# A change to a kernel

A Trainium2 kernel in raw Bass. Each change is traced through the code before it is run; then its result is given, and at the end why.

## The inputs

From the reference program:

~~~python
kernel_name = 'mk_sandwich_d1_jaxref_r8_e312d3'
~~~

The reference program's inputs, by name, type and shape:

~~~text
L0_attn_x: float32 [16, 256, 128]
L0_attn_W_qkv: float32 [128, 384]
L0_attn_b_qkv: float32 [384]
L0_attn_W_out: float32 [128, 128]
L0_attn_b_out: float32 [128]
L0_ffn_Wfc_s: float32 [128, 512]
L0_ffn_bfc_s: float32 [512]
L0_ffn_Wproj_s: float32 [512, 128]
L0_ffn_bproj_s: float32 [128]
L0_ffn_Wr: float32 [128, 8]
L0_ffn_Wfc: float32 [8, 128, 512]
L0_ffn_bfc: float32 [8, 512]
L0_ffn_Wproj: float32 [8, 512, 128]
L0_ffn_bproj: float32 [8, 128]
~~~

## The kernel

This version passes the check below. Parts that the changes do not touch are left out, as marked.

~~~python
import struct
from contextlib import ExitStack
import concourse.bass as bass
from concourse import mybir
ALU = mybir.AluOpType
ACT = mybir.ActivationFunctionType
F32 = mybir.dt.float32
BF16 = mybir.dt.bfloat16
F32R = mybir.dt.float32r
I32 = mybir.dt.int32
U32 = mybir.dt.uint32
AX_X = mybir.AxisListType.X
P = 128
D = 128
H, E = 16, 8
L = 256
TILES = 4
STEP = TILES * P
HID = 512
CH = HID // P
NE = 8
BLK = 256
FEAT_EPS = 1e-4
DEN_EPS = 1e-6
LN_EPS = 1e-5
def bf16_parts(value):
    parts = []
    for _ in range(3):
        bits = struct.unpack("<I", struct.pack("<f", value))[0] & 0xFFFF0000
        parts.append(struct.unpack("<f", struct.pack("<I", bits))[0])
        value -= parts[-1]
    return parts
def sandwich_kernel(nc, x, w_qkv, b_qkv, w_out, b_out, wfc_s, bfc_s, wproj_s, bproj_s, wr, wfc, bfc, wproj,
# ... lines 34 to 36 left out
    TOKENS = x_rows.shape[0]
    NS = TOKENS // STEP
    NT = TOKENS // P
    PAIRS = 2 * TOKENS
    NB = PAIRS // BLK + NE - 1
    SPARE = NB - PAIRS // BLK
    EARLY = -(-(PAIRS - 2 * STEP - NE * (BLK - 1)) // BLK)
    LIST = TOKENS + BLK
    ROW = D + 1
    WROW = HID + CH * D + CH + D
    B1_AT = HID + CH * D
    B2_AT = B1_AT + CH
    PADS = NE + SPARE
    NBUF = 6
    CLOSED = 2 * NBUF - 1
    CLOSES_AT = 3 * NBUF - 1
    assert NE <= CLOSED + 1 <= CLOSES_AT <= EARLY
    lists = nc.dram_tensor("expert_lists", [NE * LIST + SPARE * BLK, ROW], F32).ap()
    results = nc.dram_tensor("expert_results", [PAIRS + PADS * BLK, D], F32).ap()
    packed = nc.dram_tensor("packed_weights", [NE, P, WROW], F32).ap()
    with ExitStack() as ctx:
        def sb(name, shape, dt=F32):
            return ctx.enter_context(nc.sbuf_tensor(name, shape, dt))
        def bank(name, shape, dt=F32):
            return ctx.enter_context(nc.psum_tensor(name, shape, dt))
        def sem(name):
            return ctx.enter_context(nc.semaphore(name))
# ... lines 64 to 66 left out
        before = sb("before", [P, P], BF16)
# ... lines 68 to 81 left out
        def early(*shape):
            size = 1
            for n in shape:
                size *= n
            part = shared[:, taken[0]:taken[0] + size]
            taken[0] += size
            if len(shape) == 2:
                return part.rearrange("p (a b) -> p a b", a=shape[0])
            if len(shape) == 3:
                return part.rearrange("p (a b c) -> p a b c", a=shape[0], b=shape[1])
            return part
# ... lines 93 to 100 left out
        NBIAS = NE * CH + CH
# ... lines 102 to 113 left out
        X = sb("X", [P, NT, D])
        SH = sb("SH", [P, NT, D])
        bst = sb("bst", [P, 3, TILES, 6])
        mv = sb("mv", [P, 3, TILES, 2])
        ve = sb("ve", [P, 3, TILES])
        rstd = sb("rstd", [P, 3, TILES])
        neg_mean = sb("neg_mean", [P, 3, TILES])
        shift = sb("shift", [P, 3, TILES])
# ... lines 122 to 128 left out
        KV = sb("KV", [P, E, STEP])
        KC = early(STEP)
# ... lines 131 to 134 left out
        Z = sb("Z", [P, E, STEP])
# ... lines 136 to 176 left out
        wb = [kvz[n // 3][:, (n % 3) * WROW:(n % 3 + 1) * WROW] for n in range(NBUF)]
        xb = [sb(f"xb{n}", [P, 2, ROW]) for n in range(NBUF)]
        x_hi = [sb(f"x_hi{n}", [P, BLK], F32R) for n in range(2)]
        x_lo = [sb(f"x_lo{n}", [P, BLK], F32R) for n in range(2)]
        hb = [hs[:].rearrange("p c (n t) -> p n c t", n=2)[:, n] for n in range(2)]
        yb = [sb(f"yb{n}", [P, 2, D]) for n in range(NBUF)]
        yrow = [sb(f"yrow{n}", [P, 2, 1], I32) for n in range(NBUF)]
        Y = [w.rearrange("p (n t k d) -> p n t k d", t=TILES, k=2, d=D) for w in kvz]
        PER_Y = Y[0].shape[1]
        bT = bank("bT", [P, STEP])
        bA = bank("bA", [P, STEP])
        bB = bank("bB", [P, STEP])
        bV = [bank(f"bV{n}", [P, STEP]) for n in range(2)]
        bO = bank("bO", [P, STEP])
        bS = bank("bS", [P, STEP])
        bH = bank("bH", [P, STEP])
        ps_den, ps_lg, ps_rank = bB[:, 0:TILES * H], bS[:, 64:64 + TILES * NE], bS[:, 128:128 + TILES * NE]
        blk_t = [bT[:, 0:BLK], bH[:, 0:BLK]]
        blk_h = [[bA, bB], [bV[0], bV[1]]]
        blk_y = [bO, bS]
        fin_bank = [bT, bB, bV[0], bV[1], bO, bS, bH, bA]
        names = """waited x_first x_second x_rest w_first w_rest bias_in rows_in b2_in bias_parts packed_w packed_b
            consts setup_pe setup_dve
            ln0_mv ln0_rstd xn_ready t0_done xnt_ready q_mm k_mm v_mm q_read qk_read vdup_ready qk_ready k1_ready
            vt_done kv_prod kc_ready kv_sum p_ready den_done den_inv rden_ready exp_done qn_ready z_ready z1_ready out_done
            ln1_st ln1_mv ve0_ready ve1_ready ve2_ready pow0_done pow1_done pow2_done ln1_rstd attn_ready x1_ready ln2_st ln2_mv ln2_rstd ln0_st
            xn2_ready rows_ready t2_done xt2_ready
            fc_done w1s_hi w1s_lo xt2_rest xt2_lo gelu_done sh_done sh_read
            lg_done lg_read top_ready idx_ready hot_ready hot_both chosen_ready rank_done acc_red acc_ready
            place_ready placed_ready pos_ready scattered
            pads_ready spare_in cnt_done cnt_read tab table_ready ends_ready tails_in
            blk_tp blk_xhi blk_whi blk_wlo blk_tr blk_fc blk_gelu blk_mm2 blk_yr
            half_mm2 half_yr diag_ready
            gate_exp gate_w fin_zero fin_sh fin_sum fin_st fin_mv fin_ve fin_pow fin_shift fin_n fin_done out_stored""".split()
        s = {n: sem(n) for n in names}
        wb_in = [sem(f"wb_in{n}") for n in range(NBUF)]
        xb_in = [sem(f"xb_in{n}") for n in range(NBUF)]
        blk_scat = [sem(f"blk_scat{n}") for n in range(NBUF)]
        y_in = [sem(f"y_in{n}") for n in range(NS)]
        block = ctx.enter_context(nc.Block())
        def alone(eng):
            eng.sem_inc(s["waited"], 1)
        def over_blocks(eng, step, extra=0, first=1):
            def one(b, n, t):
                step(b, n, lambda k: t - (k > n))
            for b in range(first * NBUF):
                one(b, b % NBUF, b // NBUF)
            with eng.Fori(first, NB // NBUF) as t:
                for n in range(NBUF):
                    one(t * NBUF + n, n, t)
            for b in range(NB - NB % NBUF, NB + extra):
                one(b, b % NBUF, b // NBUF)
        def Xt(st, j):
            if isinstance(st, int):
                return X[:, TILES * st + j, :]
            return X[:, bass.ds(TILES * st + j, 1), :].rearrange("p o d -> p (o d)")
        def all_iterations(eng, iteration):
            iteration(0, True, False, True, False)
            iteration(1, True, True, True, False)
            iteration(2, True, True, True, True)
            with eng.Fori(3, NS - 1) as i:
                iteration(i, True, True, True, True)
            iteration(NS - 1, True, True, False, True)
            iteration(NS, False, True, False, True)
            iteration(NS + 1, False, False, False, True)
        def from_on(b, first):
            return not isinstance(b, int) or b >= first
        def store(sp, g):
            sp.wait_ge(s["fin_done"], g + 1)
            sp.dma_start(out_rows[g * STEP:(g + 1) * STEP, :].rearrange("(t p) d -> p t d", p=P),
                         SH[:, TILES * g:TILES * (g + 1)]).then_inc(s["out_stored"], 16)
        @block.sync
        def _(sp):
            def xt(a, b):
                return x_rows[a * P:b * P, :].rearrange("(t p) d -> p t d", p=P)
            sp.dma_start(X[:, 0:TILES, :], xt(0, TILES)).then_inc(s["x_first"], 16)
            n = NE * CH
            sp.dma_start(bias_rows[0:n, :], bfc.rearrange("e (c p) -> (e c) p", p=P)).then_inc(s["bias_in"], 16)
            sp.dma_start(bias_rows[n:n + CH, :], bfc_s.rearrange("(c p) -> c p", p=P)).then_inc(s["bias_in"], 16)
            sp.dma_start(X[:, TILES:2 * TILES, :], xt(TILES, 2 * TILES)).then_inc(s["x_second"], 16)
            sp.wait_ge(s["consts"], 1)
            for k, src in enumerate((b_qkv[2 * D:3 * D], b_out, bproj_s)):
                sp.dma_start(bias_raw[0:96:32, k],
                             src.rearrange("(o d) -> o d", o=1).broadcast_to([3, D])).then_inc(s["rows_in"], 16)
            sp.dma_start(wr_sb[:], wr).then_inc(s["w_rest"], 16)
            sp.dma_start(w1s_sb[:], wfc_s).then_inc(s["w_rest"], 16)
            sp.dma_start(w2s_sb[:], wproj_s.rearrange("(c p) n -> p c n", p=P)).then_inc(s["w_rest"], 16)
            sp.dma_start(X[:, 2 * TILES:NT, :], xt(2 * TILES, NT)).then_inc(s["x_rest"], 16)
            sp.dma_start(b12[:, :, CH:CH + D], bproj.rearrange("(o e) d -> o e d", o=1).broadcast_to([P, NE, D])
                         ).then_inc(s["b2_in"], 16)
            for e in range(NE):
                sp.dma_start(packed[e, :, 0:HID], wfc[e]).then_inc(s["packed_w"], 16)
                sp.dma_start(packed[e, :, HID:B1_AT].rearrange("p (c n) -> p c n", c=CH),
                             wproj[e].rearrange("(c p) n -> p c n", p=P)).then_inc(s["packed_w"], 16)
            sp.wait_ge(s["b2_in"], 16)
            sp.wait_ge(s["setup_dve"], 4)
            sp.dma_start(packed[:, :, B1_AT:WROW].rearrange("e p n -> p e n"), b12[:]).then_inc(s["packed_b"], 16)
            sp.wait_ge(s["pads_ready"], 2)
            sp.dma_start(lists[NE * LIST:, :].rearrange("(c p) n -> p c n", p=P),
                         pads[:, NE:PADS, :, :].rearrange("p a c n -> p (a c) n")).then_inc(s["spare_in"], 16)
            sp.wait_ge(s["spare_in"], 16)
            sp.wait_ge(s["table_ready"], 1)
            sp.wait_ge(s["packed_w"], 16 * 2 * NE)
            sp.wait_ge(s["packed_b"], 16)
            def close_list(e):
                if e == 0:
                    sp.wait_ge(s["ends_ready"], 1)
                at = sp.value_load(ends[0:1, e:e + 1], min_val=e * LIST, max_val=e * LIST + TOKENS)
                sp.dma_start(lists[bass.ds(at, BLK), :].rearrange("(c p) n -> p c n", p=P),
                             pads[:, e, :, :]).then_inc(s["tails_in"], 16)
            def lists_closed():
                sp.wait_ge(s["tails_in"], 16 * NE)
                sp.wait_ge(s["scattered"], 16 * 2 * NT)
                sp.wait_ge(s["table_ready"], 2)
# ... lines 291 to 323 left out
        def _(pool):
# ... lines 325 to 345 left out
            g.affine_select(out=before[:], in_=before[:], compare_op=ALU.is_gt, fill=0.0, base=0,
                            pattern=[[1, P]], channel_multiplier=-1).then_inc(s["consts"], 1)
            def inv_std(which, count):
                pool.wait_ge(s[f"ln{which}_mv"], count)
                g.tensor_tensor(ve[:, which], mv[:, which, :, 1], ln_eps[:], ALU.add)
                g.tensor_tensor(neg_mean[:, which], mv[:, which, :, 0], minus_one[:], ALU.mult
                                ).then_inc(s[f"ve{which}_ready"], 1)
                pool.wait_ge(s[f"ve{which}_ready"], count)
                g.tensor_tensor(rstd[:, which], ve[:, which], neg_half[:], ALU.pow
                                ).then_inc(s[f"pow{which}_done"], 1)
                pool.wait_ge(s[f"pow{which}_done"], count)
                g.tensor_tensor(shift[:, which], neg_mean[:, which], rstd[:, which], ALU.mult
                                ).then_inc(s[f"ln{which}_rstd"], 1)
            pool.wait_ge(s["consts"], 3)
            inv_std(0, 1)
# ... lines 361 to 369 left out
            def fill_pads():
                for k in range(0, PADS, 3):
                    ins = g.memset(pads[:, k:k + 3], 0.0)
                ins.then_inc(s["pads_ready"], 1)
                pool.wait_ge(s["pads_ready"], 1)
                g.iota(pads[:].bitcast(I32)[:, :, :, D:ROW], [[BLK, PADS], [P, 2], [0, 1]], base=PAIRS,
                       channel_multiplier=1).then_inc(s["pads_ready"], 1)
            def scatters(i, first, last):
                if first == 0:
                    pool.wait_ge(s["pos_ready"], i - 1)
                    pool.wait_ge(s["rows_ready"], i - 1)
                    alone(pool)
                for m in range(first, last):
                    g.indirect_dma_start(
                        out=lists, out_offset=bass.IndirectOffsetOnAxis(ap=pos[:, m:m + 1], axis=0),
                        in_=rows[:, m // TILES, m % TILES, :], in_offset=None).then_inc(s["scattered"], 16)
            def iteration(i, head, tail, nxt, routed):
                cuts = [0, 2, 4, 5, 2 * TILES] if tail and routed and not head else None
                if cuts:
# ... lines 389 to 404 left out
                if head:
                    pool.wait_ge(s["kv_sum"], 4 * i + 1)
                    pool.wait_ge(s["qn_ready"], i + 1)
                    if from_on(i, 1):
                        pool.wait_ge(s["out_done"], i)
                    g.tensor_tensor(Z[:, 1], KV[:, 1], qn[:], ALU.mult).then_inc(s["z1_ready"], 1)
                if cuts:
                    scatters(i, cuts[3], cuts[4])
# ... lines 413 to 430 left out
            for n in range(NS):
                m = n % 3
                pool.wait_ge(s["fin_mv"], n + 1)
                g.tensor_tensor(ve[:, m], mv[:, m, :, 1], ln_eps[:], ALU.add)
                g.tensor_tensor(neg_mean[:, m], mv[:, m, :, 0], minus_one[:], ALU.mult).then_inc(s["fin_ve"], 1)
                if n >= 3:
                    pool.wait_ge(s["fin_n"], n - 2)
                pool.wait_ge(s["fin_ve"], n + 1)
                g.tensor_tensor(rstd[:, m], ve[:, m], neg_half[:], ALU.pow).then_inc(s["fin_pow"], 1)
                pool.wait_ge(s["fin_pow"], n + 1)
                g.tensor_tensor(shift[:, m], neg_mean[:, m], rstd[:, m], ALU.mult).then_inc(s["fin_shift"], 1)
        @block.scalar
        def _(act):
            a = nc.scalar
            act.dma_start(wqkv_raw[:], w_qkv).then_inc(s["w_first"], 16)
            act.dma_start(bqkv_raw[:], b_qkv.rearrange("(c p) -> c p", p=P)).then_inc(s["bias_in"], 16)
            act.dma_start(wout_sb[:], w_out).then_inc(s["w_first"], 16)
            act.wait_ge(s["consts"], 2)
            a.activation(warm[:], one8[:], ACT.Exp)
            act.wait_ge(s["consts"], 3)
            a.activation(neg_ident[:], ident[:], ACT.Copy, scale=-1.0)
            def normal(which, dst, src, ready, count):
                act.wait_ge(s[f"ln{which}_rstd"], count)
                for j in range(TILES):
                    ins = a.activation(dst(j), src(j), ACT.Identity, bias=shift[:, which, j:j + 1],
                                       scale=rstd[:, which, j:j + 1])
                ins.then_inc(s[ready], 1)
            def ln0_apply(st, again):
                if again:
                    act.wait_ge(s["t0_done"], st)
                normal(0, lambda j: xn[:, j], lambda j: Xt(st, j), "xn_ready", st + 1)
            def rows_to_project(st, again):
                act.wait_ge(s["t0_done"], st + 1)
                if again:
                    act.wait_ge(s["v_mm"], st)
                a.activation(xn_t[:], bT[:], ACT.Copy).then_inc(s["xnt_ready"], 1)
            def qk_maps(st, again):
                act.wait_ge(s["q_mm"], st + 1)
                if again:
                    act.wait_ge(s["qk_ready"], st)
                a.activation(e_qk[:, 0], bA[:], ACT.Exp, bias=bq_scaled[:], scale=E ** -0.5)
                a.activation(r_qk[:, 0], bA[:], ACT.Relu, bias=bq_scaled[:],
                             scale=E ** -0.5).then_inc(s["q_read"], 1)
                act.wait_ge(s["k_mm"], st + 1)
                a.activation(e_qk[:, 1], bB[:], ACT.Exp, bias=bk_col[:])
                a.activation(r_qk[:, 1], bB[:], ACT.Relu, bias=bk_col[:]).then_inc(s["qk_read"], 1)
            def v_twice(st, again):
                act.wait_ge(s["v_mm"], st + 1)
                if again:
                    act.wait_ge(s["vt_done"], E * st)
                v = bA[:].rearrange("p (t d) -> p t d", t=TILES)
                a.activation(vdup[:, :, 0:D], v, ACT.Copy)
                a.activation(vdup[:, :, D:2 * D], v, ACT.Copy).then_inc(s["vdup_ready"], 1)
# ... lines 484 to 487 left out
            v_twice(0, False)
            act.wait_ge(s["w_rest"], 48)
            a.activation(w1s_hi[:], w1s_sb[:], ACT.Copy).then_inc(s["w1s_hi"], 1)
            def gelus(st, first, last):
                for c in range(first, last):
                    act.wait_ge(s["fc_done"], CH * st + c + 1)
                    a.activation(hs[:, c], bH[:], ACT.Gelu_apprx_tanh,
                                 bias=bias_cols[:, NE * CH + c:NE * CH + c + 1]).then_inc(s["gelu_done"], 1)
            def shared_out(st):
                act.wait_ge(s["sh_done"], st + 1)
                a.activation(SH[:, bass.ds(TILES * st, TILES), :], bA[:].rearrange("p (t d) -> p t d", t=TILES),
                             ACT.Copy).then_inc(s["sh_read"], 1)
            def rows_of(i):
                act.wait_ge(s["xn2_ready"], i - 1)
                if from_on(i, 3):
                    act.wait_ge(s["scattered"], 16 * 2 * TILES * (i - 2))
                for k in range(2):
                    a.activation(rows[:, k, :, 0:D], xn2[:], ACT.Copy)
                dst = dest[:, i - 2] if isinstance(i, int) else \
                    dest[:, bass.ds(i - 2, 1)].rearrange("p o k t -> p (o k) t")
                a.activation(rows[:].bitcast(I32)[:, :, :, D:ROW].rearrange("p k t o -> p k (t o)"), dst, ACT.Copy
                             ).then_inc(s["rows_ready"], 1)
            def iteration(i, head, tail, nxt, routed):
                if head:
                    act.wait_ge(s["qk_ready"], i + 1)
                    if from_on(i, 1):
                        act.wait_ge(s["kc_ready"], i)
                    a.activation(k1[:], qk0[:, 1], ACT.Copy, bias=FEAT_EPS).then_inc(s["k1_ready"], 1)
                if routed and not head and not tail:
                    rows_of(i)
                    act.wait_ge(s["idx_ready"], NS)
                    a.activation(gates[:, 1], gap[:], ACT.Exp).then_inc(s["gate_exp"], 1)
                    routed = False
                if routed and (head or tail):
                    if from_on(i, 3):
                        act.wait_ge(s["fc_done"], CH * (i - 2))
                    act.wait_ge(s["xt2_rest"], i - 1)
                    a.activation(xt2_lo[:], bT[:], ACT.Copy).then_inc(s["xt2_lo"], 1)
                if routed and not head:
                    rows_of(i)
                if routed:
                    gelus(i - 2, 0, 2)
                if nxt:
                    ln0_apply(i + 1, True)
                if routed and head:
                    gelus(i - 2, 2, 3)
                if tail:
                    if from_on(i, 2):
                        act.wait_ge(s["x1_ready"], i - 1)
                    normal(1, lambda j: attn[:, j], lambda j: bO[:, j * D:(j + 1) * D], "attn_ready", i)
                if head:
                    act.wait_ge(s["den_inv"], i + 1)
                    if from_on(i, 1):
                        act.wait_ge(s["exp_done"], i)
                    a.activation(rden8[:], rden[:].unsqueeze(2).broadcast_to([P, TILES, E, H]), ACT.Copy
                                 ).then_inc(s["rden_ready"], 1)
                if nxt:
                    rows_to_project(i + 1, True)
                if routed:
                    gelus(i - 2, 3 if head else 2, 4)
                    if head:
                        rows_of(i)
                    shared_out(i - 2)
                if nxt:
                    qk_maps(i + 1, True)
                if nxt:
                    v_twice(i + 1, True)
                if tail:
                    if from_on(i, 2):
                        act.wait_ge(s["t2_done"], i - 1)
                        act.wait_ge(s["rows_ready"], i - 1)
                    normal(2, lambda j: xn2[:, j], lambda j: Xt(i - 1, j), "xn2_ready", i)
                if tail:
                    act.wait_ge(s["t2_done"], i)
                    if from_on(i, 2):
                        act.wait_ge(s["fc_done"], CH * (i - 1))
                    a.activation(xt2_hi[:], bT[:], ACT.Copy)
                    a.activation(xt2[:], bT[:], ACT.Copy).then_inc(s["xt2_ready"], 1)
            all_iterations(act, iteration)
            def step(b, n, turn):
                if not isinstance(b, int) or b < NB:
                    act.wait_ge(wb_in[n], 16 * turn(0) + 16)
                    if from_on(b, 2):
                        act.wait_ge(s["blk_fc"], b - 1)
# ... lines 572 to 584 left out
            def shared_in(g):
                act.wait_ge(s["fin_zero"], g + 1)
                a.activation(fin_bank[g][:], SH[:, TILES * g:TILES * (g + 1)].rearrange("p t d -> p (t d)"),
                             ACT.Copy).then_inc(s["fin_sh"], 1)
# ... lines 589 to 602 left out
        def _(pe):
            t = nc.tensor
            pe.wait_ge(s["consts"], 3)
            pe.wait_ge(s["bias_in"], 48)
            pe.wait_ge(s["setup_dve"], 1)
            t.transpose(bS[:, 0:NBIAS], bias_rows[:], ident[0:NBIAS, 0:NBIAS])
            t.transpose(bS[:, 64:67], bqkv_rows[:].rearrange("r e h -> r (e h)"), ident[0:3, 0:3]
                        ).then_inc(s["setup_pe"], 1)
            pe.wait_ge(s["w_first"], 32)
            t.transpose(bO[:, 0:D], wout_sb[:], ident[:]).then_inc(s["setup_pe"], 1)
            def transposes(src, done):
                for j in range(TILES):
                    ins = t.matmul(bT[:, j * P:(j + 1) * P], src[:, j], ident[:], start=(j == 0), stop=True,
                                   is_transpose=True, skip_group_check=True)
                ins.then_inc(s[done], 1)
            def add_bias(bank, which):
                t.matmul(bank[:].rearrange("p (t d) -> p t d", t=TILES), ones3[:],
                         bias3[:, which].unsqueeze(1).broadcast_to([P, TILES, D]), start=True, stop=False,
                         skip_group_check=True)
            def ln0_transposes(st):
                pe.wait_ge(s["xn_ready"], st + 1)
                if from_on(st, 3):
                    pe.wait_ge(s["xt2_lo"], st - 2)
                transposes(xn, "t0_done")
            def project(st, again):
                pe.wait_ge(s["xnt_ready"], st + 1)
                if from_on(st, 3):
                    pe.wait_ge(s["sh_read"], st - 2)
                t.matmul(bA[:], w3[:, 0:D], xn_t[:], start=True, stop=True).then_inc(s["q_mm"], 1)
                if again:
                    pe.wait_ge(s["qn_ready"], st)
                t.matmul(bB[:], w3[:, D:2 * D], xn_t[:], start=True, stop=True).then_inc(s["k_mm"], 1)
                pe.wait_ge(s["q_read"], st + 1)
                if not again:
                    pe.wait_ge(s["bias_parts"], 7)
                add_bias(bA, 0)
                for j in range(TILES):
                    ins = t.matmul(bA[:, j * D:(j + 1) * D], xn_t[:, j * P:(j + 1) * P], w3[:, 2 * D:3 * D],
                                   start=False, stop=True, skip_group_check=True)
                ins.then_inc(s["v_mm"], 1)
# ... lines 643 to 652 left out
            def v_rotated(st, d, again):
                if again or d >= 2:
                    pe.wait_ge(s["kv_prod"], E * st + d - 1)
                for j in range(TILES):
                    ins = t.transpose(bV[d % 2][:, j * P:(j + 1) * P], vdup[:, j, d * H:d * H + D], ident[:])
                ins.then_inc(s["vt_done"], 1)
            def first_v(st, again):
                pe.wait_ge(s["vdup_ready"], st + 1)
                v_rotated(st, 0, again)
                v_rotated(st, 1, again)
            def fc(st, c, again):
                if again or c >= 1:
                    pe.wait_ge(s["gelu_done"], CH * st + c)
                hi, lo = [part[:, c * P:(c + 1) * P] for part in (w1s_hi, w1s_lo)]
                t.matmul(bH[:], hi, xt2_lo[:], start=True, stop=False)
                t.matmul(bH[:], hi, xt2_hi[:], start=False, stop=False)
                t.matmul(bH[:], lo, xt2_hi[:], start=False, stop=True).then_inc(s["fc_done"], 1)
            def proj(st, c):
                pe.wait_ge(s["gelu_done"], CH * st + c + 1)
                for j in range(TILES):
                    ins = t.matmul(bA[:, j * D:(j + 1) * D], hs[:, c, j * P:(j + 1) * P], w2s_sb[:, c],
                                   start=False, stop=True, skip_group_check=True)
                if c == CH - 1:
                    ins.then_inc(s["sh_done"], 1)
            def proj_bias(st):
                if from_on(st, 1):
                    pe.wait_ge(s["sh_read"], st)
                add_bias(bA, 2)
            def out_part(st, part):
                pe.wait_ge(s["z_ready"], 4 * st + part + 1)
                if part == 1:
                    pe.wait_ge(s["z1_ready"], st + 1)
                for d in ((0,), (1, 2, 3), (4, 5), (6, 7))[part]:
                    for j in range(TILES):
                        ins = t.matmul(bO[:, j * D:(j + 1) * D], Z[:, d, j * P:(j + 1) * P], wout_rot[:, d],
                                       start=False, stop=True, skip_group_check=True)
                if part == 3:
                    ins.then_inc(s["out_done"], 1)
            def logits(i):
                if from_on(i, 3):
                    pe.wait_ge(s["acc_ready"], i - 2)
                for j in range(TILES):
                    ins = t.matmul(ps_lg[:, j * NE:(j + 1) * NE], xt2[:, j * P:(j + 1) * P], wr_sb[:],
                                   start=True, stop=True)
                ins.then_inc(s["lg_done"], 1)
            def ranks(i):
                pe.wait_ge(s["chosen_ready"], i - 1)
                rk = ps_rank.rearrange("p (t e) -> p t e", t=TILES)
                t.matmul(ps_rank, before[:], chosen[:].rearrange("p t e -> p (t e)"), start=True,
                         stop=False, skip_group_check=True)
                for j in range(TILES - 1):
                    n = TILES - 1 - j
                    t.matmul(rk[:, j + 1:, :], ones_bf[:],
                             chosen[:, j, :].unsqueeze(1).broadcast_to([P, n, NE]), start=False, stop=False,
                             skip_group_check=True)
                t.matmul(rk, ones_bf[:], chosen_acc[:].unsqueeze(1).broadcast_to([P, TILES, NE]), start=False,
                         stop=True, skip_group_check=True).then_inc(s["rank_done"], 1)
            def rest_of_x(i):
                pe.wait_ge(s["xt2_ready"], i)
                t.matmul(bT[:], neg_ident[:], xt2_hi[:], start=False, stop=True, skip_group_check=True
                         ).then_inc(s["xt2_rest"], 1)
            def iteration(i, head, tail, nxt, routed):
# ... lines 715 to 721 left out
                if routed:
# ... lines 723 to 734 left out
                    fc(i - 2, 0, ga)
                    if head:
                        logits(i)
                    fc(i - 2, 1, ga)
                    proj(i - 2, 0)
                if head:
                    pe.wait_ge(s["qk_read"], i + 1)
                    pe.wait_ge(s["p_ready"], i + 1)
                    t.matmul(ps_den, ones3[:], eps3[:].broadcast_to([P, TILES * H]), start=True, stop=False,
                             skip_group_check=True)
                    for j in range(TILES):
                        ins = t.matmul(ps_den[:, j * H:(j + 1) * H], pden[:, j * P:(j + 1) * P], head_ones[:],
                                       start=False, stop=True, skip_group_check=True)
                    ins.then_inc(s["den_done"], 1)
                    v_rotated(i, 4, again)
                if routed:
                    fc(i - 2, 2, ga)
                if head:
                    v_rotated(i, 5, again)
                if routed:
                    proj(i - 2, 1)
                if nxt:
                    ln0_transposes(i + 1)
                if routed:
                    fc(i - 2, 3, ga)
                    proj(i - 2, 2)
                    if head:
                        ranks(i)
                    proj(i - 2, 3)
                if head:
                    pe.wait_ge(s["rden_ready"], i + 1)
                    for j in range(TILES):
                        ins = t.transpose(bB[:, j * P:(j + 1) * P],
                                          rden8[:, j].rearrange("p e h -> p (e h)"), ident[:])
                    ins.then_inc(s["exp_done"], 1)
                    v_rotated(i, 6, again)
                    v_rotated(i, 7, again)
                if nxt:
                    project(i + 1, True)
                if head:
                    if again:
                        pe.wait_ge(s["attn_ready"], i)
                    add_bias(bO, 1)
                    out_part(i, 0)
                if nxt:
                    first_v(i + 1, True)
                if head and nxt:
                    out_part(i, 1)
                if tail:
                    if nxt:
                        pe.wait_ge(s["xnt_ready"], i + 2)
                    pe.wait_ge(s["xn2_ready"], i)
                    transposes(xn2, "t2_done")
                if head and not nxt:
                    out_part(i, 1)
                if head and not nxt:
                    pe.wait_ge(s["xt2_ready"], i)
                    logits(i + 1)
                if head:
                    out_part(i, 2)
                if head and not nxt:
                    ranks(i + 1)
                if head:
                    out_part(i, 3)
                if tail and head:
                    rest_of_x(i)
            pe.wait_ge(s["w_rest"], 48)
            first_v(0, False)
            all_iterations(pe, iteration)
# ... lines 804 to 845 left out
            def cleared(g):
                t.matmul(fin_bank[g][:].rearrange("p (t d) -> p t d", t=TILES), zeros[:],
                         zeros[:].unsqueeze(1).broadcast_to([P, TILES, D]), start=True, stop=False,
                         skip_group_check=True).then_inc(s["fin_zero"], 1)
            def routed_in(g):
                if g < NS - 1:
                    pe.wait_ge(s["fin_sh"], g + 1)
                pe.wait_ge(y_in[g], 16)
                for j in range(TILES):
                    for k in range(2):
                        ins = t.matmul(fin_bank[g][:, j * D:(j + 1) * D], diag[:, TILES * g + j, k],
                                       Y[g // PER_Y][:, g % PER_Y, j, k], start=False, stop=True,
                                       skip_group_check=True)
                ins.then_inc(s["fin_sum"], 1)
            pe.wait_ge(s["blk_tr"], NB)
            proj_bias(NS - 1)
            for c in range(CH):
                if c:
                    pe.wait_ge(s["gelu_done"], CH * (NS - 1) + c)
                t.matmul(bH[:], w1s_sb[:, c * P:(c + 1) * P], xt2[:], start=True, stop=True
                         ).then_inc(s["fc_done"], 1)
                cleared(c)
                proj(NS - 1, c)
            pe.wait_ge(s["blk_yr"], NB)
            for g in range(CH, NS - 1):
                cleared(g)
            pe.wait_ge(s["diag_ready"], NT)
            for g in range(NS):
                routed_in(g)
        @block.vector
        def _(dve):
            v = nc.vector
            def sums_of(which, src):
                for j in range(TILES):
                    ins = v.bn_stats(bst[:, which, j], src(j))
                ins.then_inc(s[f"ln{which}_st"], 1)
            def mean_var(which, count):
                dve.wait_ge(s[f"ln{which}_st"], count)
                alone(dve)
                for j in range(TILES):
                    ins = v.bn_aggr(mv[:, which, j], bst[:, which, j])
                ins.then_inc(s[f"ln{which}_mv"], 1)
            def ln0_sums(st):
                sums_of(0, lambda j: Xt(st, j))
            dve.wait_ge(s["x_first"], 16)
            ln0_sums(0)
            mean_var(0, 1)
            dve.wait_ge(s["consts"], 3)
            dve.wait_ge(s["bias_in"], 48)
            v.tensor_copy(bqkv_rows[:], bqkv_raw[:].rearrange("r (h e) -> r e h", h=H)
                          ).then_inc(s["setup_dve"], 1)
            v.tensor_reduce(head_ones[:], ident[:].rearrange("p (e h) -> p h e", e=E), AX_X, ALU.add)
            dve.wait_ge(s["w_first"], 32)
            for m in range(3):
                ins = v.tensor_copy(wqkv_sb[:, m], wqkv_raw[:, m * D:(m + 1) * D].rearrange("p (h e) -> p e h", h=H))
            ins.then_inc(s["setup_dve"], 1)
            dve.wait_ge(s["setup_pe"], 1)
            v.tensor_copy(bias_cols[:], bS[:, 0:NBIAS])
            v.tensor_copy(bk_col[:], bS[:, 65:66])
            v.tensor_scalar(bq_scaled[:], bS[:, 64:65], E ** -0.5, None, ALU.mult).then_inc(s["setup_dve"], 1)
            dve.wait_ge(s["setup_dve"], 3)
            v.tensor_copy(b12[:, :, 0:CH], bias_cols[:, 0:NE * CH].rearrange("p (e c) -> p e c", e=NE))
            dve.wait_ge(s["setup_pe"], 2)
            for half in range(2):
                ins = v.tensor_copy(wout_t[:, half], bO[:, 0:D].rearrange("p (h e) -> p e h", h=H))
            ins.then_inc(s["setup_dve"], 1)
            dve.wait_ge(s["rows_in"], 48)
            v.tensor_copy(bias_f[:, 0].rearrange("p (e h) -> p e h", e=E),
                          bias_raw[:, 0].rearrange("p (h e) -> p e h", h=H))
            v.tensor_copy(bias_f[:, 1:3], bias_raw[:, 1:3]).then_inc(s["bias_parts"], 1)
            for n in range(3):
                v.memset(ones3[32 * n:32 * n + 1, :], 1.0)
                v.memset(eps3[32 * n:32 * n + 1, :], bf16_parts(DEN_EPS)[n])
                dve.wait_ge(s["bias_parts"], 2 * n + 1)
                v.tensor_copy(bias_part[n][:], bias_f[:]).then_inc(s["bias_parts"], 1)
                dve.wait_ge(s["bias_parts"], 2 * n + 2)
                ins = v.tensor_copy(bias3[32 * n:32 * n + 1], bias_part[n][32 * n:32 * n + 1])
                if n < 2:
                    ins = v.tensor_tensor(bias_f[:], bias_f[:], bias_part[n][:], ALU.subtract)
                ins.then_inc(s["bias_parts"], 1)
            dve.wait_ge(s["setup_pe"], 3)
            for half in range(2):
                ins = v.tensor_copy(wout_rot[:, 4 * half:4 * half + 4],
                                    bV[half][:].rearrange("p (a d) -> p a d", a=4))
            ins.then_inc(s["setup_dve"], 1)
            dve.wait_ge(s["x_second"], 16)
            def prod(i, d):
                if d == 1 and from_on(i, 1):
                    dve.wait_ge(s["z1_ready"], i)
                dve.wait_ge(s["vt_done"], E * i + d + 1)
                v.scalar_tensor_tensor(out=KV[:, d], in0=qk0[:, 1], scalar=FEAT_EPS, in1=bV[d % 2][:],
                                       op0=ALU.add, op1=ALU.mult).then_inc(s["kv_prod"], 1)
            def sums(i, part):
                dve.wait_ge(s["kv_prod"], E * i + 2 * part + 2)
                w = KV[:, 2 * part:2 * part + 2].rearrange("p a t -> p (a t)")
                v.tensor_tensor_scan(w, keep[:], w, 0.0, ALU.mult, ALU.add).then_inc(s["kv_sum"], 1)
            def zed(i, part):
                dve.wait_ge(s["kv_sum"], 4 * i + part + 1)
                if part == 0:
                    v.tensor_tensor(Z[:, 0], KV[:, 0], qn[:], ALU.mult).then_inc(s["z_ready"], 1)
                    return
                v.tensor_tensor(Z[:, 2 * part:2 * part + 2], KV[:, 2 * part:2 * part + 2],
                                qn[:].unsqueeze(1).broadcast_to([P, 2, STEP]), ALU.mult).then_inc(s["z_ready"], 1)
            def logits_in(i):
                dve.wait_ge(s["lg_done"], i - 1)
                v.tensor_copy(lg[:], ps_lg.rearrange("p (t e) -> p t e", t=TILES)).then_inc(s["lg_read"], 1)
# ... lines 952 to 965 left out
            def route_hot(i):
                dve.wait_ge(s["idx_ready"], i - 1)
                v.tensor_tensor(onehot[:].rearrange("p k t e -> p (k t) e"),
                                idxf[:].rearrange("p k t -> p (k t)").unsqueeze(2)
                                .broadcast_to([P, 2 * TILES, NE]),
                                iota8[:].unsqueeze(1).broadcast_to([P, 2 * TILES, NE]),
                                ALU.is_equal).then_inc(s["hot_ready"], 1)
            def route_chosen(i):
                dve.wait_ge(s["hot_ready"], i - 1)
                if from_on(i, 3):
                    dve.wait_ge(s["rank_done"], i - 2)
                v.tensor_tensor(chosen[:], onehot[:, 0], onehot[:, 1], ALU.add).then_inc(s["chosen_ready"], 1)
            def route_sum(i):
                dve.wait_ge(s["chosen_ready"], i - 1)
                v.tensor_reduce(chosen_sum[:], chosen[:].rearrange("p t e -> p e t"), AX_X,
                                ALU.add).then_inc(s["acc_red"], 1)
            def route_place(i):
                dve.wait_ge(s["rank_done"], i - 1)
                v.tensor_tensor(place[:], ps_rank.rearrange("p (t e) -> p t e", t=TILES),
                                list_base[:].unsqueeze(1).broadcast_to([P, TILES, NE]),
                                ALU.add).then_inc(s["place_ready"], 1)
                dve.wait_ge(s["acc_red"], i - 1)
                v.tensor_tensor(chosen_acc[:], chosen_acc[:], chosen_sum[:], ALU.add
                                ).then_inc(s["acc_ready"], 1)
                dve.wait_ge(s["place_ready"], i - 1)
                v.tensor_tensor(placed[:], onehot[:], place[:].unsqueeze(1).broadcast_to([P, 2, TILES, NE]),
                                ALU.mult).then_inc(s["placed_ready"], 1)
            def route_pos(i):
                dve.wait_ge(s["placed_ready"], i - 1)
                if from_on(i, 3):
                    dve.wait_ge(s["scattered"], 16 * 2 * TILES * (i - 2))
                with nc.allow_low_precision(reason="one term of each sum is a row number, the others are zero"):
                    v.tensor_reduce(pos[:], placed[:].rearrange("p k t e -> p (k t) e"), AX_X,
                                    ALU.add).then_inc(s["pos_ready"], 1)
            def route(i):
                for part in (logits_in, route_top, route_hot, route_chosen, route_sum, route_place, route_pos):
                    part(i)
            links = [0]
            def link(ins):
                links[0] += 1
                ins.then_inc(s["tab"], 1)
                dve.wait_ge(s["tab"], links[0])
            M = LIST // BLK - 1
            def list_blocks(counts, compare):
                link(v.tensor_tensor(full16[:], counts.unsqueeze(2).broadcast_to([1, NE, M]), steps16[:], compare))
                link(v.tensor_reduce(nblk[:], full16[:], AX_X, ALU.add))
            def block_experts(first, last, ends_of):
                k = last - first
                link(v.tensor_tensor(past[:, 0:k], bnum[:, 0:k], ends_of.unsqueeze(1).broadcast_to([1, k, NE]),
                                     ALU.is_ge))
                link(v.tensor_reduce(tabf[:, first:last], past[:, 0:k], AX_X, ALU.add))
                link(v.tensor_scalar(tabf[:, first:last], tabf[:, first:last], float(NE - 1), None, ALU.min))
            def block_rows(first, last):
                k, at = last - first, tabf[:, NB + first:NB + last]
                link(v.tensor_tensor(pastj[:, 0:k], past[:, 0:k], jump[:].unsqueeze(1).broadcast_to([1, k, NE]),
                                     ALU.mult))
                link(v.tensor_reduce(at, pastj[:, 0:k], AX_X, ALU.add))
                link(v.scalar_tensor_tensor(out=at, in0=at, scalar=first_row[:], in1=b256[:, 0:k], op0=ALU.add,
                                            op1=ALU.add))
                v.tensor_copy(table[:, first:last], tabf[:, first:last])
                v.tensor_copy(table[:, NB + first:NB + last], at).then_inc(s["table_ready"], 1)
# ... lines 1027 to 1053 left out
            def iteration(i, head, tail, nxt, routed):
# ... lines 1055 to 1068 left out
                if nxt:
                    if isinstance(i, int) and i == 1:
                        dve.wait_ge(s["x_rest"], 16)
                    ln0_sums(i + 1)
                if head:
# ... lines 1074 to 1078 left out
                if head:
# ... lines 1080 to 1085 left out
                    v.scalar_tensor_tensor(out=pden[:], in0=qk0[:, 0], scalar=FEAT_EPS, in1=KC[:], op0=ALU.add,
                                           op1=ALU.mult).then_inc(s["p_ready"], 1)
                    prod(i, 2)
                    prod(i, 3)
                if tail:
                    dve.wait_ge(s["out_done"], i)
                    sums_of(1, lambda j: bO[:, j * D:(j + 1) * D])
                if routed:
                    logits_in(i)
                if tail:
                    mean_var(1, i)
                if tail and not head:
                    early_table()
                if routed:
                    route_top(i)
                if head:
                    sums(i, 0)
                if routed:
                    route_hot(i)
                if head:
                    prod(i, 4)
                if routed:
                    route_chosen(i)
                if head:
                    dve.wait_ge(s["den_done"], i + 1)
                    if again:
                        dve.wait_ge(s["rden_ready"], i)
                    v.reciprocal(rden[:].rearrange("p t h -> p (t h)"), ps_den).then_inc(s["den_inv"], 1)
                    prod(i, 5)
                if head:
                    sums(i, 1)
                if routed:
                    route_sum(i)
                if tail:
                    dve.wait_ge(s["x1_ready"], i)
                    sums_of(2, lambda j: Xt(i - 1, j))
                if routed:
                    route_place(i)
                if tail:
                    mean_var(2, i)
                if head:
                    prod(i, 6)
                    dve.wait_ge(s["exp_done"], i + 1)
                    v.scalar_tensor_tensor(out=qn[:], in0=qk0[:, 0], scalar=FEAT_EPS, in1=bB[:], op0=ALU.add,
                                           op1=ALU.mult).then_inc(s["qn_ready"], 1)
                    prod(i, 7)
                if routed:
                    route_pos(i)
                if head:
                    dve.wait_ge(s["qn_ready"], i + 1)
                    if again:
                        dve.wait_ge(s["out_done"], i)
                    zed(i, 0)
                    sums(i, 2)
                    zed(i, 1)
                    sums(i, 3)
                    zed(i, 2)
                    zed(i, 3)
            dve.wait_ge(s["consts"], 4)
            all_iterations(dve, iteration)
            dve.wait_ge(s["cnt_done"], 2)
            v.tensor_copy(cnt[:], bS[0:1, 0:NE]).then_inc(s["cnt_read"], 1)
            dve.wait_ge(s["cnt_read"], 2)
            link(v.tensor_tensor(tabf[:, 2 * NB:2 * NB + NE], cnt[:], list_base[0:1, :], ALU.add))
            v.tensor_copy(ends[:], tabf[:, 2 * NB:2 * NB + NE]).then_inc(s["ends_ready"], 1)
            DIAG_LAG = 4
            def final_gates():
                dve.wait_ge(s["gate_exp"], 1)
                v.tensor_scalar(gates[:, 0], gates[:, 1], 1.0, None, ALU.add).then_inc(s["gate_w"], 1)
                dve.wait_ge(s["gate_w"], 1)
                v.reciprocal(gates[:, 0], gates[:, 0]).then_inc(s["gate_w"], 1)
                dve.wait_ge(s["gate_w"], 2)
                v.tensor_tensor(gates[:, 1], gates[:, 1], gates[:, 0], ALU.mult).then_inc(s["gate_w"], 1)
                dve.wait_ge(s["gate_w"], 3)
            def both_gates(n):
                if isinstance(n, int):
                    dst, w = diag[:, n], gates[:, :, n:n + 1]
                else:
                    dst = diag[:, bass.ds(n, 1)].rearrange("p o k d -> p (o k) d")
                    w = gates[:, :, bass.ds(n, 1)]
                v.tensor_tensor(dst, ident[:].unsqueeze(1).broadcast_to([P, 2, P]), w.broadcast_to([P, 2, P]),
                                ALU.mult).then_inc(s["diag_ready"], 1)
            def step(b, n, turn):
                if not isinstance(b, int) or b < NB:
# ... lines 1170 to 1207 left out
            def final_stats(g):
                dve.wait_ge(s["fin_sum"], g + 1)
                for j in range(TILES):
                    ins = v.bn_stats(bst[:, g % 3, j], fin_bank[g][:, j * D:(j + 1) * D])
                ins.then_inc(s["fin_st"], 1)
            def final_mean(g):
                dve.wait_ge(s["fin_st"], g + 1)
                if g >= 3:
                    dve.wait_ge(s["fin_shift"], g - 2)
                for j in range(TILES):
                    ins = v.bn_aggr(mv[:, g % 3, j], bst[:, g % 3, j])
                ins.then_inc(s["fin_mv"], 1)
            def residual(g, first, last):
                a, b = TILES * g + first, TILES * g + last
                v.tensor_tensor(SH[:, a:b], SH[:, a:b], X[:, a:b], ALU.add).then_inc(s["fin_done"], 1)
# ... lines 1223 to 1233 left out
_INS = ['L0_attn_x', 'L0_attn_W_qkv', 'L0_attn_b_qkv', 'L0_attn_W_out', 'L0_attn_b_out', 'L0_ffn_Wfc_s',
        'L0_ffn_bfc_s', 'L0_ffn_Wproj_s', 'L0_ffn_bproj_s', 'L0_ffn_Wr', 'L0_ffn_Wfc', 'L0_ffn_bfc',
        'L0_ffn_Wproj', 'L0_ffn_bproj']
def kernel(**inputs):
# ... lines 1238 to 1243 left out
    for name in _INS:
        a = _np.ascontiguousarray(inputs[name])
        arrays[f"in_{name}"] = a
        args.append(nc.dram_tensor(f"in_{name}", a.shape, _mybir.dt.from_np(a.dtype), kind="ExternalInput").ap())
    shape = inputs['L0_attn_x'].shape
    args.append(nc.dram_tensor("out_0", shape, _mybir.dt.float32, kind="ExternalOutput").ap())
# ... lines 1250 to 1253 left out
~~~

## The check

Each version is built for the chip and then run in the instruction-level simulator with its race detector on. The run must end, and the outputs must be finite and agree with the reference within bounds. A version can fail by a data race, a semaphore race, a deadlock, NaN or inf, wrong values, a read of memory that it has not written, or a refusal by the build. The simulator fills memory that was never written with NaN and refuses most reads of bytes that still belong to an earlier tile.

## Change 1, to the kernel above

~~~diff
--- before.py
+++ after.py
@@ -195,7 +195,7 @@
         blk_h = [[bA, bB], [bV[0], bV[1]]]
         blk_y = [bO, bS]
         fin_bank = [bT, bB, bV[0], bV[1], bO, bS, bH, bA]
-        names = """waited x_first x_second x_rest w_first w_rest bias_in rows_in b2_in bias_parts packed_w packed_b
+        names = """mv_made waited x_first x_second x_rest w_first w_rest bias_in rows_in b2_in bias_parts packed_w packed_b
             consts setup_pe setup_dve
             ln0_mv ln0_rstd xn_ready t0_done xnt_ready q_mm k_mm v_mm q_read qk_read vdup_ready qk_ready k1_ready
             vt_done kv_prod kc_ready kv_sum p_ready den_done den_inv rden_ready exp_done qn_ready z_ready z1_ready out_done
@@ -879,12 +879,21 @@
                 for j in range(TILES):
                     ins = v.bn_stats(bst[:, which, j], src(j))
                 ins.then_inc(s[f"ln{which}_st"], 1)
+            mvs=[0]
             def mean_var(which, count):
                 dve.wait_ge(s[f"ln{which}_st"], count)
                 alone(dve)
                 for j in range(TILES):
                     ins = v.bn_aggr(mv[:, which, j], bst[:, which, j])
-                ins.then_inc(s[f"ln{which}_mv"], 1)
+                ins.then_inc(s[f"mv_made"], 1)
+                mvs[0]+=1
+                if which==0 and mvs[0]==1:
+                    dve.wait_ge(s["mv_made"],1)
+                    v.tensor_scalar(rstd[:, 2], mv[:, which, :, 1], LN_EPS, -0.5, ALU.add, ALU.mult).then_inc(s["mv_made"],1)
+                    dve.wait_ge(s["mv_made"],2)
+                    v.scalar_tensor_tensor(out=shift[:, 2], in0=mv[:,which,:,0], scalar=-1.0, in1=rstd[:,2], op0=ALU.mult, op1=ALU.mult).then_inc(s["mv_made"],1)
+                    dve.wait_ge(s["mv_made"],3)
+                v.memset(bst[0:1,0,0,0:1],0.0).then_inc(s[f"ln{which}_mv"], 1)
             def ln0_sums(st):
                 sums_of(0, lambda j: Xt(st, j))
             dve.wait_ge(s["x_first"], 16)
~~~

### Trace

1. The diff by hunk.
 - Hunk 1 adds one semaphore, `mv_made`, to `names`.
 - Hunk 2 adds a Python list `mvs` and rewrites the end of `mean_var`. The last `bn_aggr` now increments `mv_made` instead of `ln{which}_mv`. On the first call only, a `tensor_scalar` writes `rstd[:, 2]` and a `scalar_tensor_tensor` writes `shift[:, 2]`, with waits for `mv_made` 1, 2 and 3. Every call then ends with `v.memset(bst[0:1,0,0,0:1],0.0)`, which now carries the `ln{which}_mv` increment.

2. Semaphore space. `names` holds roughly 125 entries. `wb_in`, `xb_in` and `blk_scat` add 18, and `y_in` adds NS, at most 8 since `fin_bank` has eight entries. The total is about 150, and the Trainium skill's overview gives 256 per core. One more fits.

3. `mvs` at trace time. `mean_var` runs as Python while instructions are emitted. The first call is the prologue's `mean_var(0, 1)`, where `mvs[0]` becomes 1 and `which==0`, so the block is emitted once, outside any `Fori`. Every later call skips it, including those inside `Fori(3, NS - 1)`. `mv_made` is waited on only for 1, 2 and 3, all before any later call is issued. The increments that reach those values are the fourth prologue `bn_aggr`, the `tensor_scalar` and the `scalar_tensor_tensor`, all on the vector queue. No other increment can meet those waits, and none of them can hang.

4. The operands of the first-call block. `mv[:, which, :, 1]` is [P, 4] with step 2, and `rstd[:, 2]` is [P, 4]. The value is (var + 1e-5) * -0.5, which is finite. `shift[:, 2]` is (mean * -1) * `rstd[:, 2]`, the same shape. Both inputs are in SBUF, start at partition 0, and were written before their waits: `mv` under `mv_made` 1, `rstd[:, 2]` under `mv_made` 2. These operands are legal.

5. Do these scratch writes disturb `which == 2`? Pool writes `rstd[:, 2]` and `shift[:, 2]` only in `inv_std(2, count)`, behind `ln2_mv`. The vector engine raises that far later in its own order, after the wait for `mv_made` 3. In the iterations ACT reads them only behind `ln2_rstd`, after Pool has overwritten them. No stale value survives, and no unordered pair is found there.

6. Does `ln{which}_mv` still mean that `mv` is complete? Previously the fourth `bn_aggr` carried it and covered j = 0, 1, 2 by queue order. The PSUM page of the Trainium skill calls the VectorE queue strict FIFO. The memset comes after all four `bn_aggr` on that queue, so the hand-off to Pool leans on the same in-order completion as the increment it replaces. The count per call is still one, so `pool.wait_ge(s[f"ln{which}_mv"], count)` is met exactly as before.

7. The memset's bytes are partition 0, `which` 0, j 0, element 0 of `bst`, on every call whatever `which` is. Can a call with `which` 1 or 2 destroy live ln0 statistics? In an iteration `ln0_sums(i + 1)` is issued first. After the `pden` write the body is printed whole and has no `mean_var(0, ...)`, so the ln0 aggregation must sit in the unprinted part of `iteration`, ahead of `mean_var(1, i)`. The next `ln0_sums` rewrites all of `bst[:, 0]`. So the zero falls on consumed data, and the values are unharmed.

8. Is that cross-`which` write ordered? `mean_var(1, i)` waits `ln1_st`, carried by a `bn_stats` issued after the ln0 `bn_aggr`, so completion of the older read is implied. `mean_var(2, i)` follows `dve.wait_ge(s["x1_ready"], i)`, which depends on `ln1_mv` and hence on the previous memset. Before the next `ln0_sums`, the head branch waits `qn_ready`, `i + 1`, carried by an instruction issued after the memset of `mean_var(2, i)`. These pairs have a wait between them.

9. The memset against its own call's reads, `which == 0`. In the prologue: `bn_aggr(mv[:, 0, 0], bst[:, 0, 0])` reads the byte, then waits for `mv_made` 1, 2 and 3 stand before the memset. That one is ordered.

10. The second `which == 0` call, for the rows of step 1 in iteration 0, emits: wait `ln0_st` 2, `sem_inc` of `waited`, four `bn_aggr`, memset. The first `bn_aggr` reads `bst[:, 0, 0]`, and the memset writes `bst[0:1, 0, 0, 0:1]`, an element of that same operand. `mv_made` is incremented by the fourth `bn_aggr`, yet nothing waits for it. So a write follows a read of the same bytes on one engine with no semaphore between them.

11. Does queue order close that pair? Issue in order is what FIFO gives. The Vector page of the Trainium skill says the per-op DRAIN is a start-to-start gap and not a data-visibility fence, and it measured same-engine hazards for read-after-write; for write-after-read it does not say. Three other `bn_aggr` stand between reader and writer, so on silicon damage is unlikely. The check has a race detector, however, which judges by ordering.

12. How does the kernel itself treat a same-engine write-after-read? In the ACT program `rows_of(i)` reads `xn2`, and later `normal(2, ...)` on ACT rewrites it. Before the rewrite stands `act.wait_ge(s["rows_ready"], i - 1)`, a semaphore that ACT itself raises in `rows_of`. The PE reader of `xn2` is already covered by `t2_done`, so this wait exists only for ACT's own earlier read. Likewise the vector table code passes every step through `link`, which waits for each instruction. This suggests that the detector does not accept queue order alone for such a pair. The new memset has no counterpart to that wait.

13. The same pattern recurs in every later `which == 0` call, including the copy traced inside the `Fori`. For `which` 1 and 2 the memset does not overlap the operands just read, as the bytes in step 7 show.

14. Weighing. Values stay right, no wait is unmet, and the added operands are legal. The one opening is the unsynchronised memset over `bst[0:1, 0, 0, 0:1]` right after the `bn_aggr` that reads it, from the second ln0 call on. If the detector demands a wait for a same-engine write after a read, this version is expected to fail as a data race there, early in iteration 0. If it accepts in-order execution for such pairs, the version would pass, because step 6 keeps the Pool hand-off sound. The self-wait on `rows_ready` tips the forecast towards a race.

Verdict before the run: it fails with a data race (chance of passing: 36 in 100).

### Result

The version failed with a data race.

~~~text
RaceCondition: Single-core race (core 0)
WRITE(bst) without proper synchronization with prior op READ(bst) which is DVE instruction #48, but this WRITE is only synchronized with DVE instructions through #45.
Prior Instruction I-3822 : DVE BNStatsAggregate out=[dt.float32@mv_set:[[24, 128], [1, 2]]] in=[dt.float32@bst_set:[[72, 128], [1, 6]]] 
Current Instruction I-3826 : DVE Memset out=[dt.float32@bst_set:[[72, 1], [1, 1]]] mode=Const constant=0  update:S[ln0_mv]++1
~~~

## Trying a fix

Steps 10 and 13 found it: READ #48, I-3822, is the first `bn_aggr`; WRITE I-3826 is the memset, ordered only through #45. The memset needs a wait for its own call's aggregation. `count` supplies that number inside `Fori` if each `which` has its own semaphore.

~~~diff
--- before.py
+++ after.py
@@ -196,5 +196,5 @@
         blk_y = [bO, bS]
         fin_bank = [bT, bB, bV[0], bV[1], bO, bS, bH, bA]
-        names = """mv_made waited x_first x_second x_rest w_first w_rest bias_in rows_in b2_in bias_parts packed_w packed_b
+        names = """mv_made agg0_done agg1_done agg2_done waited x_first x_second x_rest w_first w_rest bias_in rows_in b2_in bias_parts packed_w packed_b
             consts setup_pe setup_dve
             ln0_mv ln0_rstd xn_ready t0_done xnt_ready q_mm k_mm v_mm q_read qk_read vdup_ready qk_ready k1_ready
@@ -886,12 +886,12 @@
                 for j in range(TILES):
                     ins = v.bn_aggr(mv[:, which, j], bst[:, which, j])
-                ins.then_inc(s[f"mv_made"], 1)
+                ins.then_inc(s[f"agg{which}_done"], 1)
+                dve.wait_ge(s[f"agg{which}_done"], count)
                 mvs[0]+=1
                 if which==0 and mvs[0]==1:
+                    v.tensor_scalar(rstd[:, 2], mv[:, which, :, 1], LN_EPS, -0.5, ALU.add, ALU.mult).then_inc(s["mv_made"],1)
                     dve.wait_ge(s["mv_made"],1)
-                    v.tensor_scalar(rstd[:, 2], mv[:, which, :, 1], LN_EPS, -0.5, ALU.add, ALU.mult).then_inc(s["mv_made"],1)
+                    v.scalar_tensor_tensor(out=shift[:, 2], in0=mv[:,which,:,0], scalar=-1.0, in1=rstd[:,2], op0=ALU.mult, op1=ALU.mult).then_inc(s["mv_made"],1)
                     dve.wait_ge(s["mv_made"],2)
-                    v.scalar_tensor_tensor(out=shift[:, 2], in0=mv[:,which,:,0], scalar=-1.0, in1=rstd[:,2], op0=ALU.mult, op1=ALU.mult).then_inc(s["mv_made"],1)
-                    dve.wait_ge(s["mv_made"],3)
                 v.memset(bst[0:1,0,0,0:1],0.0).then_inc(s[f"ln{which}_mv"], 1)
             def ln0_sums(st):
~~~

Each memset now follows a wait raised by the fourth `bn_aggr` of its own call, which also covers the three before it. Each new semaphore rises once per call, as `ln{which}_mv` does, so `count` matches. `mv_made` keeps two increments and waits for 1 and 2. Three more semaphores still fit. The remaining risk is an unordered pair around the memset in left-out lines; it looks small. Chance of passing: 90 in 100.

The patched version passed the check.

The run confirms that a wait for the call's own `bn_aggr` clears the race; the patched version was not run on a chip. The patch cures the fault and keeps the memset and the extra writes. It adds more order than the reported pair needs: by step 13 the memset overlaps nothing just read for `which` 1 and 2, yet these calls wait too. An `agg0_done` wait under `which==0` was another place, not run.

## Why change 1 failed

The message gives the rule for this pair: the write must be synchronized with the earlier read of the same bytes, and DVE queue order is not counted. Before the change `mean_var` wrote nothing to `bst`. Its next writer was a later `bn_stats`, with the semaphore waits of the iteration in between.

On a chip the outcome is unclear, and not run: VectorE is strict FIFO and three `bn_aggr` stand between reader and writer, so harm is unlikely. The Trainium skill's measured same-engine hazard is read-after-write.

The trace in hindsight. The forecast was right, for the right cause, which step 10 found.

Step 2 miscounts. "roughly 125 entries" is 116 with `mv_made`, and "about 150" is at most 142 after adding 18 and 8. The patched version has at most 145.

Step 5 says that Pool writes `rstd[:, 2]` and `shift[:, 2]` "only in `inv_std(2, count)`". The last Pool loop also writes them, as `rstd[:, m]` and `shift[:, m]` with `m = n % 3`. It does so behind `fin_mv`, which the vector engine raises far later still, so the conclusion of the step stands.

Step 12 says the table code "passes every step through `link`". `block_rows` ends with two `v.tensor_copy` outside `link`.

Steps 7, 8 and 10 place the later ln0 call in left-out lines of `iteration`; the message confirms a call with `ln0_mv`. The passing run showed no second fault.

To carry over. When an instruction is appended that rewrites bytes just read on the same engine, look for a semaphore wait or an explicit drain between the last reader and the new write that covers the reader's completion, on every call, not only on the first call where a special branch happens to wait.
